# A change to a kernel

A Trainium2 kernel in Tile. Each change is traced through the code before it is run; then its result is given, and at the end why.

## The inputs

The reference program's inputs, by name, type and shape:

~~~text
x: float32 [4, 512, 256]
ctx_1024: float32 [4, 1024, 256]
mask_BxSxS2_bf1: bool [4, 512, 1024]
L0_xattn_w_sim: float32 [768]
L0_xattn_b_sim: float32 [1]
L0_xattn_W_qv: float32 [1024, 256]
L0_xattn_b_qv: float32 [256]
L0_ffn_gate_w: float32 [12, 256]
L0_ffn_expert_bias: float32 [12]
L0_ffn_w1: float32 [8, 512, 256]
L0_ffn_w2: float32 [8, 256, 512]
L1_xattn_Wq: float32 [256, 256]
L1_xattn_Wkv: float32 [256, 512]
L1_xattn_Wo: float32 [256, 256]
L1_ffn_Wg: float32 [256, 8]
L1_ffn_alpha: float32 [8]
L1_ffn_ln_w: float32 [8, 256]
L1_ffn_ln_b: float32 [8, 256]
L1_ffn_fc1_w: float32 [8, 256, 1024]
L1_ffn_fc1_b: float32 [8, 1024]
L1_ffn_fc2_w: float32 [8, 1024, 256]
L1_ffn_fc2_b: float32 [8, 256]
~~~

## The kernel

This version passes the check below.

~~~python
from contextlib import ExitStack
import concourse.bass as bass
import concourse.tile as tile
from concourse import mybir
from concourse.masks import make_identity, make_upper_triangular
from concourse._compat import with_exitstack
F32 = mybir.dt.float32
BF16 = mybir.dt.bfloat16
I32 = mybir.dt.int32
U8 = mybir.dt.uint8
AF = mybir.ActivationFunctionType
ALU = mybir.AluOpType
AX = mybir.AxisListType
PSUM = bass.MemoryType.PSUM
P = 128
NB = 4
S = 512
NT = S // P
M = 1024
NJ = M // P
D = 256
NC = D // P
NH = 4
HD = 64
EX = 8
ET0 = 12
FF0 = 512
FF1 = 1024
EPS = 1e-5
REGION = NB * S
ROW = D + 2
TILES = NB * S * 2 // P + EX - 1
RING = 3
W1ROW = NC * FF1 + 2 * NC + FF1 // P
ATT_SCALE = 0.125
MASKED = 3.0e38
LEAST = -1.0e38
TAKEN = -3.0e38
GROUPS = ((28, 32), (35, 37))
@with_exitstack
def two_layers(ctx: ExitStack, tc: tile.TileContext, io, out):
    nc = tc.nc
    const = ctx.enter_context(tc.tile_pool(name="const", bufs=1))
    res = ctx.enter_context(tc.tile_pool(name="res", bufs=1))
    k8 = ctx.enter_context(tc.tile_pool(name="k8", bufs=6))
    big = ctx.enter_context(tc.tile_pool(name="big", bufs=2))
    k4 = ctx.enter_context(tc.tile_pool(name="k4", bufs=12))
    sm = ctx.enter_context(tc.tile_pool(name="sm", bufs=4))
    ps_s = ctx.enter_context(tc.tile_pool(name="ps_s", bufs=2, space=PSUM))
    ps_t = ctx.enter_context(tc.tile_pool(name="ps_t", bufs=2, space=PSUM))
    ps_m = ctx.enter_context(tc.tile_pool(name="ps_m", bufs=2, space=PSUM))
    dram = ctx.enter_context(tc.tile_pool(name="dram", bufs=1, space=bass.MemoryType.DRAM))
    def t8(shape, name, dt=F32):
        return k8.tile(shape, dt, tag="k8", name=name)
    def t4(shape, name, dt=F32):
        return k4.tile(shape, dt, tag="k4", name=name)
    def tbig(name):
        return big.tile([P, NJ, S], F32, tag="big", name=name)
    def tsmall(shape, tag, dt=F32):
        return sm.tile(shape, dt, tag=tag, name=tag, bufs=2 if tag[:3] in ("rt_", "tp_", "tt_") else None)
    def score_ps(name):
        return ps_s.tile([P, 2, 512], F32, tag="s", name=name)
    def tr_ps(name):
        return ps_t.tile([P, 512], F32, tag="t", name=name)
    def mm_ps(name):
        return ps_m.tile([P, 512], F32, tag="m", name=name)
    ident = const.tile([P, P], F32, tag="ident", name="ident")
    make_identity(nc, ident)
    ones = const.tile([P, P], F32, tag="ones", name="ones")
    nc.gpsimd.memset(ones, 1.0)
    eps = const.tile([P, 1], F32, tag="eps", name="eps")
    nc.gpsimd.memset(eps, EPS)
    desc_i = const.tile([P, ET0], I32, tag="desc_i", name="desc_i")
    nc.gpsimd.iota(desc_i, [[-1, ET0]], base=ET0, channel_multiplier=0)
    desc = const.tile([P, ET0], F32, tag="desc", name="desc")
    nc.gpsimd.tensor_copy(desc, desc_i)
    before = const.tile([P, P], F32, tag="before", name="before")
    make_upper_triangular(nc, before, 1.0, diag=False)
    token_i = const.tile([P, NB * NT + 1], I32, tag="token_i", name="token_i")
    nc.gpsimd.iota(token_i, [[P, NB * NT + 1]], base=0, channel_multiplier=1)
    token = const.tile([P, NB * NT + 1], F32, tag="token", name="token")
    nc.gpsimd.tensor_copy(token, token_i)
    spare = token[:, NB * NT : NB * NT + 1]
    spare_neg = const.tile([P, 1], F32, tag="spare_neg", name="spare_neg")
    nc.gpsimd.tensor_scalar(spare_neg, spare, -1.0, None, ALU.mult)
    base_i = const.tile([P, ET0], I32, tag="base_i", name="base_i")
    nc.gpsimd.iota(base_i, [[REGION, ET0]], base=0, channel_multiplier=0)
    base = const.tile([P, ET0], F32, tag="base", name="base")
    nc.gpsimd.tensor_copy(base, base_i)
    tile_i = const.tile([P, TILES], I32, tag="tile_i", name="tile_i")
    nc.gpsimd.iota(tile_i, [[1, TILES]], base=0, channel_multiplier=0)
    tile_f = const.tile([P, TILES], F32, tag="tile_f", name="tile_f")
    nc.gpsimd.tensor_copy(tile_f, tile_i)
    rows = dram.tile([EX * REGION, ROW], F32, tag="rows", name="rows")
    acc = dram.tile([NB * S + P, D], F32, tag="acc", name="acc")
    ys = dram.tile([2 * NB * S, D], F32, tag="ys", name="ys")
    zeros = t4([P, ROW], "zeros")
    nc.gpsimd.memset(zeros, 0.0)
    nc.gpsimd.dma_start(out=acc[NB * S :, :], in_=zeros[:, 0:D])
    def after(a, b, why):
        info = mybir.DependencyInfo(mybir.DependencyClass.Sync, mybir.DependencyReason.DATA)
        tc.add_manual_dep(a.ins, b.ins.name, info, reason=why)
    def small(name, shape, src, queue=nc.sync):
        t = const.tile(shape, F32, tag=name, name=name)
        queue.dma_start(out=t, in_=src)
        return t
    nc.scalar.activation(const.tile([P, 1], F32, tag="root", name="root"), eps, AF.Sqrt, bias=eps)
    x = []
    ctxT = []
    ctxn = {}
    def load_ctxn(b):
        t = t8([P, NJ, D], f"ctxn_{b}")
        nc.sync.dma_start(out=t, in_=io["ctx"][b].rearrange("(j p) d -> p j d", p=P))
        ctxn[b] = t
    def load_x(b):
        t = res.tile([P, NT, D], F32, tag=f"x{b}", name=f"x_{b}")
        nc.sync.dma_start(out=t, in_=io["x"][b].rearrange("(t p) d -> p t d", p=P))
        x.append(t)
    def load_ctxT(b):
        t = res.tile([P, NC, M], F32, tag=f"ctxT{b}", name=f"ctxT_{b}")
        ctxT.append(t)
        return nc.sync.dma_start(out=t, in_=io["ctxT"][b].rearrange("(c p) m -> p c m", p=P))
    load_x(0)
    wsim = small("wsim", [P, 3, NC], io["w_sim"], nc.scalar)
    bsim = small("bsim", [P, 1], io["b_sim"].partition_broadcast(P), nc.scalar)
    bqv = small("bqv", [P, D], io["b_qv"].partition_broadcast(P), nc.gpsimd)
    wsim_row = small("wsim_row", [P, D], io["w_sim_row"].partition_broadcast(P), nc.gpsimd)
    load_ctxT(0)
    load_x(1)
    load_ctxn(0)
    wqv = t8([P, 8, D], "wqv")
    nc.sync.dma_start(out=wqv, in_=io["W_qv"].rearrange("(k p) d -> p k d", p=P))
    load_ctxT(1)
    for b in range(2, NB):
        load_x(b)
        last_load = load_ctxT(b)
    gate_w = small("gate_w", [P, NC, ET0], io["gate_wT"].rearrange("(c p) e -> p c e", p=P))
    gate_b = small("gate_b", [ET0, 1], io["expert_bias"])
    wg = small("wg", [P, NC, EX], io["Wg"].rearrange("(c p) e -> p c e", p=P))
    alpha = small("alpha", [P, EX], io["alpha"].partition_broadcast(P))
    fc2b = small("fc2b", [EX, D], io["fc2_b"])
    wq = small("wq", [P, NC, D], io["Wq"].rearrange("(c p) n -> p c n", p=P))
    wkv = small("wkv", [P, NC, 2 * D], io["Wkv"].rearrange("(c p) n -> p c n", p=P))
    wo = small("wo", [P, NC, D], io["Wo"].rearrange("(c p) n -> p c n", p=P))
    fills = []
    for e in range(EX):
        i = nc.gpsimd.dma_start(
            out=rows[e * REGION : (e + 1) * REGION, :].rearrange("(p k) r -> p k r", p=P),
            in_=zeros.unsqueeze(1).to_broadcast([P, REGION // P, ROW]),
        )
        after(i, last_load, "the first loads go before")
        fills.append(i)
    ys_fill = nc.gpsimd.dma_start(
        out=ys[:, :].rearrange("(p k) d -> p k d", p=P),
        in_=zeros[:, 0:D].unsqueeze(1).to_broadcast([P, 2 * NB * S // P, D]),
    )
    after(ys_fill, last_load, "the first loads go before")
    def layernorm(src, name):
        st = tsmall([P, NT, 6], "ln_st")
        mv = tsmall([P, NT, 2], "ln_mv")
        for t in range(NT):
            nc.vector.bn_stats(out=st[:, t, :], in_=src[:, t, :])
            nc.vector.bn_aggr(out=mv[:, t, :], in_=st[:, t, :])
        sd = tsmall([P, NT], "ln_sd")
        nc.scalar.activation(sd, mv[:, :, 1], AF.Sqrt, bias=eps)
        rs = tsmall([P, NT], "ln_rs")
        nc.vector.reciprocal(rs, sd)
        dst = t4([P, NT, D], name)
        for t in range(NT):
            nc.vector.tensor_scalar(
                dst[:, t, :], src[:, t, :], mv[:, t, 0:1], rs[:, t : t + 1], ALU.subtract, ALU.mult
            )
        return dst
    def transposed(src, name):
        for c in range(NC):
            pt = tr_ps(f"{name}_{c}")
            for t in range(NT):
                nc.tensor.transpose(pt[:, bass.ts(t, P)], src[:, t, bass.ts(c, P)], ident)
            yield c, pt
    def to_sbuf(dst, src, name):
        for c, pt in transposed(src, name):
            if c % 2 == 0:
                nc.vector.tensor_copy(dst[:, c, :], pt)
            else:
                nc.scalar.copy(dst[:, c, :], pt)
        return dst
    def softmax_exp(dst, src, scale, negmax):
        tot = tsmall([P, 1], "sx_tot")
        nc.scalar.activation(dst, src, AF.Exp, bias=negmax, scale=scale, accum_out=tot)
        rt = tsmall([P, 1], "sx_rt")
        nc.vector.reciprocal(rt, tot)
        nc.vector.tensor_scalar(dst, dst, rt, None, ALU.mult)
    def turn_probs(dst, p, t, name):
        for g in range(2):
            pt = tr_ps(f"{name}_{g}")
            for j in range(4):
                nc.tensor.transpose(pt[:, bass.ts(j, P)], p[:, bass.ts(4 * g + j, P)], ident)
            d = dst[:, 4 * g : 4 * g + 4, bass.ts(t, P)]
            s = pt.rearrange("p (j n) -> p j n", n=P)
            if g == 0:
                nc.vector.tensor_copy(d, s)
            else:
                nc.scalar.copy(d, s)
    def sim_prep(b):
        xn = layernorm(x[b], f"xn0_{b}")
        eT = t4([P, NC, S], f"eT_{b}")
        qT = t4([P, NC, S], f"q0T_{b}")
        for c, pt in transposed(xn, f"eTp_{b}"):
            nc.vector.tensor_copy(eT[:, c, :], pt)
            nc.vector.tensor_scalar(
                qT[:, c, :], eT[:, c, :], wsim[:, 2, c : c + 1], wsim[:, 1, c : c + 1], ALU.mult, ALU.add
            )
        negmax = tsmall([P, NT], "s0_negmax")
        r = tsmall([P, NT], "s0_r")
        for t in range(NT):
            junk = t4([P, D], f"junk_{b}_{t}")
            nc.vector.tensor_tensor_reduce(
                junk, xn[:, t, :], wsim_row, 1.0, 0.0, ALU.mult, ALU.add, r[:, t : t + 1]
            )
        nc.gpsimd.tensor_tensor(x[b], x[b], bqv.unsqueeze(1).to_broadcast([P, NT, D]), ALU.add)
        return dict(b=b, xn=xn, eT=eT, qT=qT, negmax=negmax, r=r)
    def sim_scores(st, t):
        b = st["b"]
        sp = score_ps(f"s0_{b}_{t}")
        for c in range(NC):
            for h in range(2):
                nc.tensor.matmul(
                    sp[:, h, :], st["qT"][:, c, bass.ts(t, P)], ctxT[b][:, c, bass.ts(h, 512)],
                    start=(c == 0), stop=(c == NC - 1),
                )
        spf = sp.rearrange("p h n -> p (h n)")
        nm = st["negmax"][:, t : t + 1]
        nc.vector.tensor_reduce(nm, spf, AX.X, ALU.max, negate=True)
        p = t4([P, M], f"p0_{b}_{t}")
        softmax_exp(p, spf, 1.0, nm)
        return p
    def sim_finish(st):
        b, xn, eT, aT = st["b"], st["xn"], st["eT"], st["aT"]
        mx = tsmall([P, NT], "b0_mx")
        nc.vector.scalar_tensor_tensor(mx, st["r"], bsim, st["negmax"], ALU.add, ALU.subtract)
        m1 = tsmall([P, 1], "b0_m1")
        nc.vector.tensor_reduce(m1, mx, AX.X, ALU.max)
        gp = tr_ps(f"g0_{b}")
        nc.tensor.transpose(gp[0:1, 0:P], m1, ident)
        g = tsmall([1, 1], "b0_g")
        nc.vector.tensor_reduce(g, gp[0:1, 0:P], AX.X, ALU.max, negate=True)
        hq = t4([P, NC, S], f"hqT_{b}")
        eh = t4([P, NC, S], f"ehT_{b}")
        def attend(c):
            op = mm_ps(f"hq_{b}_{c}")
            for j in range(NJ):
                nc.tensor.matmul(
                    op, ctxn[b][:, j, bass.ts(c, P)], aT[:, j, :], start=(j == 0), stop=(j == NJ - 1)
                )
            nc.scalar.copy(hq[:, c, :], op)
            nc.vector.tensor_tensor(eh[:, c, :], op, eT[:, c, :], ALU.mult)
        attend(0)
        yield
        bp = tr_ps(f"gb0_{b}")
        nc.tensor.matmul(bp[:, 0:1], ones[0:1, :], g, start=True, stop=True)
        gb = tsmall([P, 1], "b0_gb")
        nc.vector.tensor_copy(gb, bp[:, 0:1])
        eb = tsmall([P, NT], "b0_eb")
        es = tsmall([P, 1], "b0_es")
        nc.scalar.activation(eb, mx, AF.Exp, bias=gb, accum_out=es)
        attend(1)
        yield
        hp = tr_ps(f"hc0_{b}")
        nc.tensor.matmul(hp[0:1, D : D + 1], es, ones[:, 0:1], start=True, stop=True)
        for t in range(NT):
            nc.tensor.matmul(
                hp[0:1, 0:D], eb[:, t : t + 1], xn[:, t, :], start=(t == 0), stop=(t == NT - 1)
            )
        rt = tsmall([1, 1], "b0_rt")
        nc.vector.reciprocal(rt, hp[0:1, D : D + 1])
        hr = sm.tile([1, D], F32, tag="b0_hr", name=f"b0_hr_{b}", bufs=1)
        nc.vector.tensor_scalar(hr, hp[0:1, 0:D], rt, None, ALU.mult)
        ops = {}
        def products(t, k, last):
            if not last:
                ops[t] = mm_ps(f"hcq_{b}_{t}")[:, 0:D]
            op = ops[t]
            for c in range(NC):
                for i, (l, w) in enumerate(k):
                    nc.tensor.matmul(
                        op, l[:, c, bass.ts(t, P)], w(c), start=(not last and c == 0 and i == 0),
                        stop=(last and c == NC - 1),
                    )
        late = [(hq, lambda c: wqv[:, 2 + c, :]), (eh, lambda c: wqv[:, 4 + c, :])]
        for t in range(2):
            products(t, late, False)
        yield
        hp = tr_ps(f"hcc0_{b}")
        for c in range(NC):
            nc.tensor.matmul(hp[:, c : c + 1], hr[:, bass.ts(c, P)], ones[0:1, 0:1], start=True, stop=True)
        hc = tsmall([P, NC], "b0_hc")
        nc.vector.tensor_copy(hc, hp[:, 0:NC])
        weff = sm.tile([P, NC, D], F32, tag="weff", name=f"weff_{b}", bufs=1)
        for c in range(NC):
            nc.vector.scalar_tensor_tensor(
                weff[:, c, :], wqv[:, 6 + c, :], hc[:, c : c + 1], wqv[:, c, :], ALU.mult, ALU.add
            )
        for t in range(NT):
            if t >= 2:
                products(t, late, False)
            products(t, [(eT, lambda c: weff[:, c, :])], True)
            nc.vector.tensor_tensor(x[b][:, t, :], ops[t], x[b][:, t, :], ALU.add)
        yield
    def layer0_attention():
        st, ps, routes = {0: sim_prep(0)}, {}, []
        def scores(b, t):
            ps[t] = sim_scores(st[b], t)
        def turns(b, t):
            if t == 0:
                st[b]["aT"] = tbig(f"a0T_{b}")
            turn_probs(st[b]["aT"], ps.pop(t), t, f"a0t_{b}_{t}")
        load_ctxn(1)
        scores(0, 0)
        scores(0, 1)
        turns(0, 0)
        scores(0, 2)
        turns(0, 1)
        scores(0, 3)
        st[1] = sim_prep(1)
        turns(0, 2)
        turns(0, 3)
        for b in range(NB):
            more = b + 1 < NB
            fin = sim_finish(st[b])
            next(fin)
            if more:
                scores(b + 1, 0)
            if routes:
                next(routes[-1])
            next(fin)
            if more:
                scores(b + 1, 1)
            next(fin)
            if more:
                turns(b + 1, 0)
            next(fin)
            r = route_steps(L0, b)
            routes.append(r)
            next(r)
            if more:
                scores(b + 1, 2)
                turns(b + 1, 1)
                scores(b + 1, 3)
                if b + 2 < NB:
                    load_ctxn(b + 2)
                    st[b + 2] = sim_prep(b + 2)
                turns(b + 1, 2)
                next(r)
                next(r)
                turns(b + 1, 3)
                next(r)
        return r
    def ctx_room(k, shape, name):
        return res.tile(shape, F32, tag=f"ctxT{k}", name=name)
    def mha_kv(b):
        kT = ctx_room(0, [P, NC, M], "kT_2") if b == 2 else t8([P, NC, M], f"kT_{b}")
        for n in range(NC):
            for h in range(2):
                op = mm_ps(f"k_{b}_{n}_{h}")
                for c in range(NC):
                    nc.tensor.matmul(
                        op, wkv[:, c, bass.ts(n, P)], ctxT[b][:, c, bass.ts(h, 512)],
                        start=(c == 0), stop=(c == NC - 1),
                    )
                if h == 0:
                    nc.scalar.copy(kT[:, n, bass.ts(h, 512)], op)
                else:
                    nc.vector.tensor_copy(kT[:, n, bass.ts(h, 512)], op)
        v = ctx_room(1, [P, NJ, D], "v_2") if b == 2 else t8([P, NJ, D], f"v_{b}")
        for g in range(NJ // 2):
            op = mm_ps(f"v_{b}_{g}")
            for k in range(2):
                for c in range(NC):
                    nc.tensor.matmul(
                        op[:, bass.ts(k, D)], ctxT[b][:, c, bass.ts(2 * g + k, P)], wkv[:, c, D : 2 * D],
                        start=(c == 0), stop=(c == NC - 1),
                    )
            d = v[:, 2 * g : 2 * g + 2, :].rearrange("p j n -> p (j n)")
            if g % 2 == 0:
                nc.vector.tensor_copy(d, op)
            else:
                nc.scalar.copy(d, op)
        return dict(b=b, kT=kT, v=v)
    def mha_q(st):
        b = st["b"]
        mask = t4([P, NT, M], f"mask_{b}", U8)
        nc.gpsimd.dma_start(out=mask, in_=io["mask"][b].rearrange("(t p) m -> p t m", p=P))
        xn = layernorm(x[b], f"xn2_{b}")
        yield
        xT = to_sbuf(t4([P, NC, S], f"xn2T_{b}"), xn, f"xn2Tp_{b}")
        yield
        qT = t4([P, NC, S], f"q2T_{b}")
        for n in range(NC):
            op = mm_ps(f"q_{b}_{n}")
            for c in range(NC):
                nc.tensor.matmul(
                    op, wq[:, c, bass.ts(n, P)], xT[:, c, :], start=(c == 0), stop=(c == NC - 1)
                )
            if n == 0:
                nc.vector.tensor_copy(qT[:, n, :], op)
            else:
                nc.scalar.copy(qT[:, n, :], op)
        st.update(qT=qT, mask=mask)
        yield
    def mha_scores(st, n, t):
        b = st["b"]
        if n == 0:
            if t == 0:
                st["mbias"] = t8([P, NT, M], f"mbias_{b}", BF16)
            nc.vector.tensor_scalar(
                st["mbias"][:, t, :], st["mask"][:, t, :], 1.0, MASKED, ALU.subtract, ALU.mult
            )
        sps = [score_ps(f"s2_{b}_{n}_{t}_{r}") for r in range(2)]
        for k in range(2):
            for r in range(2):
                at = slice(r * HD, r * HD + HD)
                nc.tensor.matmul(
                    sps[r][:, k, :], st["qT"][at, n, bass.ts(t, P)], st["kT"][at, n, bass.ts(k, 512)],
                    start=True, stop=True,
                )
        ps = []
        tot = sm.tile([P, 2], F32, tag="s2_tot", name=f"s2_tot_{b}_{n}_{t}", bufs=6)
        for r in range(2):
            p = t4([P, M], f"p2_{b}_{n}_{t}_{r}")
            nm = tsmall([P, 1], "s2_nm")
            nc.vector.tensor_tensor_reduce(
                p, sps[r].rearrange("p h n -> p (h n)"), st["mbias"][:, t, :],
                -ATT_SCALE, -ATT_SCALE * LEAST, ALU.add, ALU.min, nm,
            )
            nc.scalar.activation(p, p, AF.Exp, bias=nm, scale=-1.0, accum_out=tot[:, r : r + 1])
            ps.append(p)
        nc.vector.reciprocal(tot, tot)
        return ps, tot
    def mha_turn(aT, p, name, ev):
        for g in range(2):
            pt = tr_ps(f"{name}_{g}")
            for j in range(4):
                nc.tensor.transpose(pt[:, bass.ts(j, P)], p[:, bass.ts(4 * g + j, P)], ident)
            d = aT[:, 512 * g : 512 * g + 512]
            if ev + g == 0:
                nc.vector.tensor_copy(d, pt)
            else:
                nc.scalar.copy(d, pt)
    def mha_turns(st, n, t, ps):
        b = st["b"]
        aT = tbig(f"a2T_{b}_{n}_{t}").rearrange("p (r k) s -> p r (k s)", r=2)
        for r, p in enumerate(ps):
            yield aT
            mha_turn(aT[:, r, :], p, f"a2t_{b}_{n}_{t}_{r}", r)
        yield
    def mha_values(st, n, t, aT, tot):
        b = st["b"]
        op2 = mm_ps(f"o_{b}_{n}_{t}")
        op = op2[:, 0:P]
        rs = sm.tile([P, 2, HD], F32, tag="s2_rs", name=f"s2_rs_{b}_{n}_{t}", bufs=3)
        nc.gpsimd.tensor_copy(rs, tot.unsqueeze(2).to_broadcast([P, 2, HD]))
        for j in range(NJ):
            for r in range(2):
                nc.tensor.matmul(
                    op[r * HD : r * HD + HD, :], st["v"][:, j, bass.ts(2 * n + r, HD)], aT[:, r, bass.ts(j, P)],
                    start=(j == 0), stop=(j == NJ - 1),
                )
        if n == 0:
            st["oT"] = sm.tile([P, NC, P], F32, tag="oT", name=f"oT_{b}_{t}", bufs=1)
        nc.tensor.transpose(op2[:, P : 2 * P], rs.rearrange("p r h -> p (r h)"), ident)
        rT = sm.tile([P, P], F32, tag="s2_rT", name=f"s2_rT_{b}_{n}_{t}", bufs=2)
        nc.scalar.copy(rT, op2[:, P : 2 * P])
        nc.vector.tensor_tensor(st["oT"][:, n, :], op, rT, ALU.mult)
    def mha_out(st, t):
        b = st["b"]
        op = mm_ps(f"wo_{b}_{t}")[:, 0:D]
        for c in range(NC):
            nc.tensor.matmul(op, st["oT"][:, c, :], wo[:, c, :], start=(c == 0), stop=(c == NC - 1))
        nc.vector.tensor_tensor(x[b][:, t, :], op, x[b][:, t, :], ALU.add)
    def layer1_attention(sts):
        units = []
        for _ in mha_q(sts[0]):
            pass
        for b in range(NB):
            units += [(b, t, n) for t in range(NT) for n in range(NC)]
        ps, aTs = {}, {}
        route, queries = None, None
        for i in range(len(units) + 4):
            if i < len(units):
                b, t, n = units[i]
                ps[i] = mha_scores(sts[b], n, t)
            if 0 <= i - 2 < len(units):
                b, t, n = units[i - 2]
                turns = mha_turns(sts[b], n, t, ps[i - 2][0])
                aTs[i - 2] = next(turns)
                next(turns)
            if 0 <= i - 4 < len(units):
                b, t, n = units[i - 4]
                if n == NC - 1:
                    mha_out(sts[b], t)
            if 0 <= i - 3 < len(units):
                b, t, n = units[i - 3]
                mha_values(sts[b], n, t, aTs.pop(i - 3), ps.pop(i - 3)[1])
            if route:
                next(route, None)
            if queries:
                next(queries, None)
            if 0 <= i - 2 < len(units):
                next(turns)
            b = i // (2 * NT) + 1
            if b < NB and i % (2 * NT) == 2:
                queries = mha_q(sts[b] if b in sts else sts.setdefault(b, mha_kv(b)))
                next(queries)
            b, k = divmod(i - 11, 2 * NT)
            if k == 0 and 0 <= b < NB:
                route = route_steps(L1, b)
                next(route)
        for _ in route:
            pass
    def top2(lg, ne, pick):
        shape = [P, NT, ne]
        by_e = desc[:, ET0 - ne :].unsqueeze(1).to_broadcast(shape)
        def over(v):
            return v.unsqueeze(2).to_broadcast(shape)
        m = []
        l = lg
        for k in range(2):
            mk = tsmall([P, NT], f"tp_m{k}")
            nc.vector.tensor_reduce(mk, l, AX.X, ALU.max)
            o = pick[:, k]
            nc.vector.tensor_tensor(o, l, over(mk), ALU.is_equal)
            nc.vector.tensor_tensor(o, o, by_e, ALU.mult)
            at = tsmall([P, NT], f"tp_at{k}")
            nc.vector.tensor_reduce(at, o, AX.X, ALU.max)
            nc.vector.tensor_tensor(o, o, over(at), ALU.is_equal)
            m.append(mk)
            if k == 0:
                l = tsmall(shape, "tp_l")
                nc.vector.scalar_tensor_tensor(l, o, TAKEN, lg, ALU.mult, ALU.add)
        d = tsmall([P, NT], "tp_d")
        nc.vector.tensor_tensor(d, m[1], m[0], ALU.subtract)
        e = tsmall([P, NT], "tp_e")
        nc.scalar.activation(e, d, AF.Exp)
        den = tsmall([P, NT], "tp_den")
        nc.vector.tensor_scalar(den, e, 1.0, None, ALU.add)
        w = tsmall([P, 2, NT], "tp_w")
        nc.vector.reciprocal(w[:, 0], den)
        nc.vector.tensor_tensor(w[:, 1], e, w[:, 0], ALU.mult)
        return w
    class Layer:
        def __init__(self, n, ne, nf, w, bias):
            self.n, self.ne, self.nf, self.w, self.bias = n, ne, nf, w, bias
            self.run = []
            self.state = {}
    L0 = Layer(0, ET0, FF0 // P, gate_w, gate_b)
    L1 = Layer(1, EX, FF1 // P, wg, None)
    scatters, row_loads, y_stores = [], [], []
    def route_norm(L, b):
        st = tsmall([P, NT, 6], "ln_st")
        mv = tsmall([P, NT, 2], "ln_mv")
        for t in range(NT):
            nc.vector.bn_stats(out=st[:, t, :], in_=x[b][:, t, :])
            nc.vector.bn_aggr(out=mv[:, t, :], in_=st[:, t, :])
        sd = tsmall([P, NT], "ln_sd")
        nc.scalar.activation(sd, mv[:, :, 1], AF.Sqrt, bias=eps)
        rs = tsmall([P, NT], "ln_rs")
        nc.vector.reciprocal(rs, sd)
        buf = t8([P, 2, NT, ROW], f"rowbuf{L.n}_{b}")
        if L.n == 0:
            xn = buf[:, 0, :, 0:D]
        else:
            xn = t4([P, NT, D], f"xn3_{b}")
            v2 = tsmall([P, NT], "rt_v2")
            nc.vector.tensor_tensor(v2, mv[:, :, 1], rs, ALU.mult)
            nc.vector.tensor_tensor(v2, v2, rs, ALU.mult)
            sd2 = tsmall([P, NT], "rt_sd2")
            nc.scalar.activation(sd2, v2, AF.Sqrt, bias=eps)
            rz = tsmall([P, NT], "rt_rz")
            nc.vector.reciprocal(rz, sd2)
        for t in range(NT):
            nc.vector.tensor_scalar(
                xn[:, t, :], x[b][:, t, :], mv[:, t, 0:1], rs[:, t : t + 1], ALU.subtract, ALU.mult
            )
        for k in range(2):
            for t in range(NT):
                if L.n == 1:
                    nc.gpsimd.tensor_scalar(buf[:, k, t, 0:D], xn[:, t, :], rz[:, t : t + 1], None, ALU.mult)
                elif k == 1:
                    nc.gpsimd.tensor_copy(buf[:, 1, t, 0:D], xn[:, t, :])
            at = token[:, b * NT : (b + 1) * NT]
            if L.n == 0 and k == 1:
                nc.gpsimd.tensor_scalar(buf[:, k, :, D], at, float(NB * S), None, ALU.add)
            else:
                nc.gpsimd.tensor_copy(buf[:, k, :, D], at)
        L.state[b] = dict(xn=xn, buf=buf)
    def route_steps(L, b):
        ne = L.ne
        route_norm(L, b)
        yield
        if L.n == 1:
            yield
        xT = to_sbuf(t4([P, NC, S], f"xn{L.n}rT_{b}"), L.state[b]["xn"], f"xn{L.n}rTp_{b}")
        yield
        lt_ps = mm_ps(f"lgT{L.n}_{b}")[0:ne, :]
        for c in range(NC):
            nc.tensor.matmul(lt_ps, L.w[:, c, :], xT[:, c, :], start=(c == 0), stop=(c == NC - 1))
        lt = t4([ET0, S], f"lgTs{L.n}_{b}")[0:ne, :]
        if L.bias is not None:
            nc.vector.tensor_scalar(lt, lt_ps, L.bias, None, ALU.add)
        else:
            nc.vector.tensor_copy(lt, lt_ps)
        yield
        lgp = mm_ps(f"lg{L.n}_{b}")[:, 0 : NT * ne].rearrange("p (t e) -> p t e", e=ne)
        for t in range(NT):
            nc.tensor.transpose(lgp[:, t, :], lt[:, bass.ts(t, P)], ident[0:ne, 0:ne])
        lg = tsmall([P, NT, ne], "rt_lg")
        nc.vector.tensor_copy(lg, lgp)
        st = L.state.pop(b)
        buf, xn = st["buf"], st["xn"]
        shape = [P, 2, NT, ne]
        pick = tsmall(shape, "rt_pick")
        w = top2(lg, ne, pick)
        cnt = tsmall([P, NT, ne], "rt_cnt")
        nc.vector.tensor_tensor(cnt, pick[:, 0], pick[:, 1], ALU.add)
        yield
        if L.n == 1:
            yield
        pp = mm_ps(f"pos{L.n}_{b}")
        at_ps = pp[:, 0 : NT * ne].rearrange("p (t e) -> p t e", e=ne)
        tot = pp[:, NT * ne : 2 * NT * ne].rearrange("p (t e) -> p t e", e=ne)
        nc.tensor.matmul(at_ps, before, cnt, start=True, stop=True)
        nc.tensor.matmul(tot, ones, cnt, start=True, stop=True)
        r = const.tile([P, NT + 1, ne], F32, tag=f"run{L.n}{b}", name=f"run{L.n}_{b}")
        nc.vector.tensor_copy(r[:, 0, :], L.run[b - 1] if b else base[:, 0:ne])
        for t in range(NT):
            nc.vector.tensor_tensor(r[:, t + 1, :], tot[:, t, :], r[:, t, :], ALU.add)
        L.run.append(r[:, NT, :])
        at = tsmall([P, NT, ne], "rt_atp")
        nc.vector.tensor_tensor(at, at_ps, r[:, 0:NT, :], ALU.add)
        tmp = tsmall(shape, "rt_tmp")
        nc.vector.tensor_tensor(tmp, pick, at.unsqueeze(1).to_broadcast(shape), ALU.mult)
        pos = tsmall([P, 2, NT], "rt_pos")
        nc.vector.tensor_reduce(pos, tmp, AX.X, ALU.add)
        pos_i = tsmall([P, 2, NT], "rt_posi", I32)
        nc.vector.tensor_copy(pos_i, pos)
        wk = tsmall([P, 2, NT], "rt_wk")
        if L.n == 0:
            nc.vector.tensor_copy(buf[:, :, :, D + 1], w)
            nc.vector.tensor_reduce(wk, pick[:, :, :, EX:], AX.X, ALU.add)
            nc.vector.tensor_tensor(wk, wk, w, ALU.mult)
            wz = tsmall([P, NT], "rt_wz")
            nc.vector.tensor_tensor(wz, wk[:, 0], wk[:, 1], ALU.add)
        else:
            al = alpha.unsqueeze(1).unsqueeze(1).to_broadcast(shape)
            tmp2 = tsmall(shape, "rt_tmp2")
            nc.vector.tensor_tensor(tmp2, pick, al, ALU.mult)
            nc.vector.tensor_reduce(wk, tmp2, AX.X, ALU.add)
            nc.vector.tensor_tensor(wk, wk, w, ALU.mult)
            nc.vector.tensor_copy(buf[:, :, :, D + 1], wk)
        for k in range(2):
            for t in range(NT):
                i = nc.gpsimd.indirect_dma_start(
                    out=rows[:, :],
                    out_offset=bass.IndirectOffsetOnAxis(ap=pos_i[:, k, t : t + 1], axis=0),
                    in_=buf[:, k, t, :], in_offset=None,
                    bounds_check=EX * REGION - 1, oob_is_err=False,
                )
                if scatters:
                    tc.declare_no_dep(i.ins, group="rows", reason="no two tokens have the same row")
                for f in fills + row_loads:
                    after(i, f, "the rows are filled, and those of the other layer read, before")
                tc.add_to_no_dep_group("rows", i.ins)
                scatters.append(i)
        if L.n == 0:
            for t in range(NT):
                xs = x[b][:, t, :]
                nc.vector.scalar_tensor_tensor(xs, xn[:, t, :], wz[:, t : t + 1], xs, ALU.mult, ALU.add)
            yield
            return
        nc.vector.tensor_tensor(pick, pick, wk.unsqueeze(3).to_broadcast(shape), ALU.mult)
        comb = tsmall([P, NT, EX], "rt_comb")
        nc.vector.tensor_tensor(comb, pick[:, 0], pick[:, 1], ALU.add)
        yield
        cp = tr_ps(f"cT_{b}")
        for k in range(NT):
            nc.tensor.transpose(cp[0:EX, bass.ts(k, P)], comb[:, k, :], ident)
        cT = t4([EX, S], f"combT_{b}")
        nc.scalar.copy(cT, cp[0:EX, :])
        yield
        for k in range(0, NT, 2):
            op = mm_ps(f"b2_{b}_{k}")
            for j in range(2):
                nc.tensor.matmul(
                    op[:, bass.ts(j, D)], cT[:, bass.ts(k + j, P)], fc2b, start=True, stop=True
                )
            xs = x[b][:, k : k + 2, :]
            nc.vector.tensor_tensor(xs, op.rearrange("p (j d) -> p j d", d=D), xs, ALU.add)
        nc.sync.dma_start(out=acc[b * S : (b + 1) * S, :].rearrange("(t p) d -> p t d", p=P), in_=x[b])
        yield
    def tile_table(L):
        lim = L.run[NB - 1][:, 0:EX]
        big_shape = [P, TILES, EX]
        n = tsmall([P, EX], "tt_n")
        nc.vector.tensor_tensor(n, lim, base[:, 0:EX], ALU.subtract)
        nc.vector.tensor_scalar(n, n, float(P - 1), None, ALU.add)
        n_i = tsmall([P, EX], "tt_ni", I32)
        nc.vector.tensor_copy(n_i, n)
        nc.vector.tensor_scalar(n_i, n_i, 7, None, ALU.logical_shift_right)
        nt = tsmall([P, EX], "tt_nt")
        nc.vector.tensor_copy(nt, n_i)
        c = tsmall([P, EX], "tt_c")
        nc.vector.tensor_copy(c[:, 0:1], nt[:, 0:1])
        for e in range(1, EX):
            nc.vector.tensor_tensor(c[:, e : e + 1], c[:, e - 1 : e], nt[:, e : e + 1], ALU.add)
        past = t4(big_shape, f"tt_past{L.n}")
        nc.vector.tensor_tensor(
            past, c.unsqueeze(1).to_broadcast(big_shape), tile_f.unsqueeze(2).to_broadcast(big_shape), ALU.is_le
        )
        ef = const.tile([P, TILES], F32, tag="tt_ef", name=f"tt_ef{L.n}")
        nc.vector.tensor_reduce(ef, past, AX.X, ALU.add)
        nc.vector.tensor_scalar(ef, ef, float(EX - 1), None, ALU.min)
        step = tsmall([P, EX], "tt_step")
        nc.vector.tensor_scalar(step, nt, float(-P), float(REGION), ALU.mult, ALU.add)
        tmp = t4(big_shape, f"tt_tmp{L.n}")
        nc.vector.tensor_tensor(tmp, past, step.unsqueeze(1).to_broadcast(big_shape), ALU.mult)
        off = const.tile([P, TILES], F32, tag="tt_off", name=f"tt_off{L.n}")
        nc.vector.tensor_reduce(off, tmp, AX.X, ALU.add)
        nc.vector.scalar_tensor_tensor(off, tile_f, float(P), off, ALU.mult, ALU.add)
        tab = const.tile([P, 3, TILES], I32, tag="tab", name=f"tab{L.n}")
        nc.vector.tensor_copy(tab[:, 0, :], ef)
        nc.vector.tensor_scalar(tab[:, 1, :], off, float(EX * REGION - P), None, ALU.min)
        nc.vector.tensor_scalar(tab[:, 2, 0:RING], ef[:, 0:RING], 0.0, None, ALU.not_equal)
        nc.vector.tensor_tensor(tab[:, 2, RING:], ef[:, RING:], ef[:, 0 : TILES - RING], ALU.not_equal)
        dl = tsmall([P, EX], "tt_dl")
        nc.vector.tensor_tensor(dl[:, 0 : EX - 1], lim[:, 1:], lim[:, 0 : EX - 1], ALU.subtract)
        nc.vector.tensor_scalar(dl[:, EX - 1 :], lim[:, EX - 1 :], -1.0, None, ALU.mult)
        nc.vector.tensor_tensor(tmp, past, dl.unsqueeze(1).to_broadcast(big_shape), ALU.mult)
        left = const.tile([P, TILES], F32, tag="tt_left", name=f"tt_left{L.n}")
        nc.vector.tensor_reduce(left, tmp, AX.X, ALU.add)
        nc.vector.tensor_tensor(left, left, off, ALU.subtract)
        nc.vector.tensor_scalar(left, left, lim[:, 0:1], None, ALU.add)
        valid = const.tile([P, TILES], F32, tag="tt_valid", name=f"tt_valid{L.n}")
        nc.vector.tensor_scalar(valid, left, token[:, 0:1], None, ALU.is_gt)
        aside = const.tile([P, TILES], F32, tag="tt_aside", name=f"tt_aside{L.n}")
        if L.n == 0:
            past_ys = float(2 * NB * S)
            nc.vector.tensor_scalar(aside, valid, -past_ys, past_ys, ALU.mult, ALU.add)
        else:
            nc.vector.tensor_scalar(aside, valid, spare_neg, spare, ALU.mult, ALU.add)
        total = const.tile([1, 1], I32, tag="tt_total", name=f"tt_total{L.n}")
        nc.vector.tensor_copy(total, c[0:1, EX - 1 :])
        return tab, valid, aside, total
    def ring_slots(L):
        slots = []
        if L.n == 0:
            for s in range(RING):
                if s % 2 == 0:
                    t = tbig(f"w0s_{s}").rearrange("p (h w) n -> p h (w n)", w=2)
                h = 2 * (s % 2)
                slots.append((t[:, h, :], t[:, h + 1, :]))
        else:
            for s in range(RING):
                w1 = res.tile([P, W1ROW], F32, tag=f"ctxT{s}", name=f"w1s_{s}")
                w2 = t8([P, FF1 // P * D], f"w2s_{s}")
                slots.append((w1, w2))
        for s in range(RING):
            for part in range(2):
                ring_load(L, slots[s], part, slice(0, 1))
        return slots
    def ring_load(L, slot, part, e, **kw):
        src = io[f"w{part + 1}p{L.n}"][e].rearrange("a p f -> p (a f)")
        nc.sync.dma_start(out=slot[part], in_=src, **kw)
    def moe(L, slots):
        nf, n = L.nf, L.n
        ff = nf * P
        tab, valid, aside, total = tile_table(L)
        rts, tos, hTs, aTs, regs = {}, {}, {}, {}, {}
        def reg(k, i, hi):
            return nc.values_load(
                tab[0:1, k, i : i + 1], engines=[mybir.EngineType.SP], min_val=0, max_val=hi,
                skip_runtime_bounds_check_because="the table is clamped to this range where it is made",
            )
        def load_rows(i):
            rt = t4([P, ROW], f"row{n}_{i}")
            ld = nc.sync.dma_start(out=rt, in_=rows[bass.ds(reg(1, i, EX * REGION - P), P), :])
            for sc in scatters:
                after(ld, sc, "a tile's rows come from any of them")
            row_loads.append(ld)
            rts[i] = rt
        def load_w(i, part):
            if part == 0:
                regs[i] = (reg(0, i, EX - 1), reg(2, i, 1))
            e, chg = regs[i]
            ring_load(L, slots[i % RING], part, bass.ds(e, 1), cond=chg, bounds_check="skip_entire_dma")
        def turn(i):
            w1 = slots[i % RING][0]
            to = sm.tile([P, 1], I32, tag="to", name=f"to{n}_{i}", bufs=6)
            nc.vector.scalar_tensor_tensor(
                to, rts[i][:, D : D + 1], valid[:, i : i + 1], aside[:, i : i + 1], ALU.mult, ALU.add
            )
            tos[i] = to
            pt = tr_ps(f"ht{n}_{i}")
            hT = t4([P, NC, P], f"hT{n}_{i}")
            for c in range(NC):
                nc.tensor.transpose(pt[:, bass.ts(c, P)], rts[i][:, bass.ts(c, P)], ident)
            if n == 0:
                nc.vector.tensor_copy(hT.rearrange("p c n -> p (c n)"), pt[:, 0:D])
            else:
                for c in range(NC):
                    at = NC * ff + c
                    nc.vector.tensor_scalar(
                        hT[:, c, :], pt[:, bass.ts(c, P)], w1[:, at : at + 1], w1[:, at + NC : at + NC + 1],
                        ALU.mult, ALU.add,
                    )
            hTs[i] = hT
        def up(i):
            w1 = slots[i % RING][0]
            hT = hTs.pop(i)
            hp = score_ps(f"hp{n}_{i}")
            aT = t4([P, nf, P], f"aT{n}_{i}") if n == 0 else tbig(f"aT{n}_{i}")[:, :, 0:P]
            for f in range(nf):
                o = hp[:, f // 4, bass.ts(f % 4, P)]
                for c in range(NC):
                    nc.tensor.matmul(
                        o, w1[:, c * ff + f * P : c * ff + f * P + P], hT[:, c, :],
                        start=(c == 0), stop=(c == NC - 1),
                    )
            if n == 0:
                nc.scalar.activation(aT.rearrange("p f n -> p (f n)"), hp[:, 0, :], AF.Silu)
            else:
                for f in range(nf):
                    at = NC * ff + 2 * NC + f
                    nc.scalar.activation(
                        aT[:, f, :], hp[:, f // 4, bass.ts(f % 4, P)], AF.Gelu_apprx_tanh, bias=w1[:, at : at + 1]
                    )
            aTs[i] = aT
        def down(i):
            w2 = slots[i % RING][1]
            aT = aTs.pop(i)
            rt = rts.pop(i)
            to = tos.pop(i)
            op = mm_ps(f"y{n}_{i}")[:, 0:D]
            for f in range(nf):
                nc.tensor.matmul(
                    op, aT[:, f, :], w2[:, f * D : f * D + D], start=(f == 0), stop=(f == nf - 1)
                )
            y = t4([P, D], f"yw{n}_{i}")
            nc.vector.tensor_scalar(y, op, rt[:, D + 1 : D + 2], None, ALU.mult)
            where = bass.IndirectOffsetOnAxis(ap=to[:, 0:1], axis=0)
            if n == 0:
                st = nc.gpsimd.indirect_dma_start(
                    out=ys[:, :], out_offset=where, in_=y, in_offset=None,
                    bounds_check=2 * NB * S - 1, oob_is_err=False,
                )
                if y_stores:
                    tc.declare_no_dep(st.ins, group="ys", reason="no two tiles have the same row")
                    after(st, ys_fill, "the rows are filled before")
                tc.add_to_no_dep_group("ys", st.ins)
                y_stores.append(st)
            else:
                nc.gpsimd.indirect_dma_start(
                    out=acc[:, :], out_offset=where, in_=y, in_offset=None,
                    bounds_check=NB * S + P - 1, oob_is_err=True, compute_op=ALU.add,
                )
        def run(lo, hi, at=None):
            for i in range(lo, min(lo + 2, hi)):
                load_rows(i)
            for i in range(lo, min(lo + RING, hi)):
                for part in range(2):
                    load_w(i, part)
            turn(lo)
            for i in range(lo, hi + 1):
                if i < hi:
                    if i + 2 < hi:
                        load_rows(i + 2)
                    up(i)
                    if i + RING < hi:
                        load_w(i + RING, 0)
                    if i + 1 < hi:
                        turn(i + 1)
                if i > lo:
                    down(i - 1)
                    if i - 1 + RING < hi:
                        load_w(i - 1 + RING, 1)
                if i == at:
                    used.append(
                        nc.values_load(
                            total[0:1, 0:1], engines=None, min_val=0, max_val=TILES,
                            skip_runtime_bounds_check_because="at most TILES: one tile of each expert is not full",
                        )
                    )
        def rest(k):
            if k == len(GROUPS[n]):
                return
            lo = GROUPS[n][k]
            with tc.If(used[0] > lo):
                run(lo, GROUPS[n][k + 1] if k + 1 < len(GROUPS[n]) else TILES)
                rest(k + 1)
        used = []
        run(0, GROUPS[n][0], 8)
        rest(0)
    def layer0_experts(route):
        slots = ring_slots(L0)
        sts = {0: mha_kv(0)}
        for _ in route:
            pass
        sts[1] = mha_kv(1)
        moe(L0, slots)
        sts[2] = mha_kv(2)
        for b in range(NB):
            y = t8([P, 2, NT, D], f"yb_{b}")
            for k in range(2):
                at = (k * NB + b) * S
                ld = nc.sync.dma_start(out=y[:, k], in_=ys[at : at + S, :].rearrange("(t p) d -> p t d", p=P))
                for i in y_stores:
                    after(ld, i, "a token's rows come from any of them")
            for k in range(2):
                nc.vector.tensor_tensor(x[b], y[:, k], x[b], ALU.add)
        return sts
    def layer1_experts():
        moe(L1, ring_slots(L1))
        nc.sync.dma_start(
            out=out.rearrange("b s d -> (b s) d").rearrange("(q r) d -> q (r d)", q=16),
            in_=acc[0 : NB * S, :].rearrange("(q r) d -> q (r d)", q=16),
        )
    with tc.manual_schedule(engines={mybir.EngineType.PE}):
        route = layer0_attention()
        with tc.manual_schedule(engines={mybir.EngineType.SP}):
            sts = layer0_experts(route)
        layer1_attention(sts)
        with tc.manual_schedule(engines={mybir.EngineType.SP}):
            layer1_experts()
def _layouts(i):
    import numpy as np
    def a(name):
        return np.asarray(i[name])
    def cols(v):
        v = v.reshape(*v.shape[:-1], v.shape[-1] // P, P)
        return np.moveaxis(v, -1, 0)
    def chunks(v):
        e, r, n = v.shape
        return v.reshape(e, r // P, P, n).transpose(0, 2, 1, 3).reshape(e, P, r // P * n)
    ctx = a("ctx_1024")
    return {
        "x": a("x"),
        "ctx": ctx,
        "ctxT": ctx.transpose(0, 2, 1),
        "mask": a("mask_BxSxS2_bf1").view(np.uint8),
        "w_sim": cols(a("L0_xattn_w_sim").reshape(3, D)),
        "b_sim": a("L0_xattn_b_sim"),
        "W_qv": a("L0_xattn_W_qv"),
        "b_qv": a("L0_xattn_b_qv"),
        "w_sim_row": a("L0_xattn_w_sim")[0:D],
        "gate_wT": a("L0_ffn_gate_w").T,
        "expert_bias": a("L0_ffn_expert_bias").reshape(ET0, 1),
        "w1p0": chunks(a("L0_ffn_w1").transpose(0, 2, 1)),
        "w2p0": chunks(a("L0_ffn_w2").transpose(0, 2, 1)),
        "Wq": a("L1_xattn_Wq"),
        "Wkv": a("L1_xattn_Wkv"),
        "Wo": a("L1_xattn_Wo"),
        "Wg": a("L1_ffn_Wg"),
        "alpha": a("L1_ffn_alpha"),
        "w1p1": np.concatenate(
            [
                chunks(a("L1_ffn_fc1_w")),
                chunks(a("L1_ffn_ln_w")[:, :, None]),
                chunks(a("L1_ffn_ln_b")[:, :, None]),
                chunks(a("L1_ffn_fc1_b")[:, :, None]),
            ],
            axis=2,
        ),
        "w2p1": chunks(a("L1_ffn_fc2_w")),
        "fc2_b": a("L1_ffn_fc2_b"),
    }
def kernel(**inputs):
    import numpy as np
    import concourse.bacc as bacc
    from concourse.bass_utils import run_bass_kernel_spmd
    nc = bacc.Bacc("TRN2", target_bir_lowering=False, num_devices=1)
    arrays, io = {}, {}
    for name, v in _layouts(inputs).items():
        v = np.ascontiguousarray(v)
        arrays[f"in_{name}"] = v
        io[name] = nc.dram_tensor(f"in_{name}", v.shape, mybir.dt.from_np(v.dtype), kind="ExternalInput").ap()
    out = nc.dram_tensor("out", (NB, S, D), F32, kind="ExternalOutput").ap()
    with tile.TileContext(nc) as tc:
        two_layers(tc, io, out)
    r = run_bass_kernel_spmd(nc, [arrays], core_ids=[0])
    return r.results[0]["out"]
~~~

## The check

Each version is built for the chip and then run in the instruction-level simulator with its race detector on. The run must end, and the outputs must be finite and agree with the reference within bounds. A version can fail by a data race, a semaphore race, a deadlock, NaN or inf, wrong values, a read of memory that it has not written, or a refusal by the build. The simulator fills memory that was never written with NaN and refuses most reads of bytes that still belong to an earlier tile. Tile gives a tile its slot at its first write; tiles of one tag take their slots in the order in which the code first writes them, while other ready work may be reordered; a deadlock over slots is found when the kernel is built.

## Change 1, to the kernel above

~~~diff
--- before.py
+++ after.py
@@ -201,8 +201,10 @@
                 nc.vector.tensor_copy(d, s)
             else:
                 nc.scalar.copy(d, s)
-    def sim_prep(b):
-        xn = layernorm(x[b], f"xn0_{b}")
+    def sim_norm(b):
+        return dict(b=b, xn=layernorm(x[b], f"xn0_{b}"))
+    def sim_prep(st):
+        b, xn = st["b"], st["xn"]
         eT = t4([P, NC, S], f"eT_{b}")
         qT = t4([P, NC, S], f"q0T_{b}")
         for c, pt in transposed(xn, f"eTp_{b}"):
@@ -210,15 +212,17 @@
             nc.vector.tensor_scalar(
                 qT[:, c, :], eT[:, c, :], wsim[:, 2, c : c + 1], wsim[:, 1, c : c + 1], ALU.mult, ALU.add
             )
-        negmax = tsmall([P, NT], "s0_negmax")
+        nc.gpsimd.tensor_tensor(x[b], x[b], bqv.unsqueeze(1).to_broadcast([P, NT, D]), ALU.add)
+        st.update(eT=eT, qT=qT, negmax=tsmall([P, NT], "s0_negmax"))
+    def sim_rows(st):
+        b, xn = st["b"], st["xn"]
         r = tsmall([P, NT], "s0_r")
         for t in range(NT):
             junk = t4([P, D], f"junk_{b}_{t}")
             nc.vector.tensor_tensor_reduce(
                 junk, xn[:, t, :], wsim_row, 1.0, 0.0, ALU.mult, ALU.add, r[:, t : t + 1]
             )
-        nc.gpsimd.tensor_tensor(x[b], x[b], bqv.unsqueeze(1).to_broadcast([P, NT, D]), ALU.add)
-        return dict(b=b, xn=xn, eT=eT, qT=qT, negmax=negmax, r=r)
+        st["r"] = r
     def sim_scores(st, t):
         b = st["b"]
         sp = score_ps(f"s0_{b}_{t}")
@@ -307,54 +311,63 @@
             nc.vector.tensor_tensor(x[b][:, t, :], ops[t], x[b][:, t, :], ALU.add)
         yield
     def layer0_attention():
-        st, ps, routes = {0: sim_prep(0)}, {}, []
+        st, ps = {0: sim_norm(0)}, {}
         def scores(b, t):
             ps[t] = sim_scores(st[b], t)
         def turns(b, t):
             if t == 0:
                 st[b]["aT"] = tbig(f"a0T_{b}")
             turn_probs(st[b]["aT"], ps.pop(t), t, f"a0t_{b}_{t}")
+        def step():
+            if route is not None:
+                next(route)
+        sim_prep(st[0])
+        st[1] = sim_norm(1)
         load_ctxn(1)
         scores(0, 0)
         scores(0, 1)
+        sim_rows(st[0])
         turns(0, 0)
         scores(0, 2)
         turns(0, 1)
         scores(0, 3)
-        st[1] = sim_prep(1)
+        sim_prep(st[1])
         turns(0, 2)
         turns(0, 3)
+        route = None
         for b in range(NB):
             more = b + 1 < NB
             fin = sim_finish(st[b])
             next(fin)
+            if b + 2 < NB:
+                st[b + 2] = sim_norm(b + 2)
+            step()
             if more:
                 scores(b + 1, 0)
-            if routes:
-                next(routes[-1])
             next(fin)
+            step()
             if more:
                 scores(b + 1, 1)
             next(fin)
+            step()
             if more:
                 turns(b + 1, 0)
             next(fin)
-            r = route_steps(L0, b)
-            routes.append(r)
-            next(r)
             if more:
+                sim_rows(st[b + 1])
                 scores(b + 1, 2)
                 turns(b + 1, 1)
                 scores(b + 1, 3)
                 if b + 2 < NB:
                     load_ctxn(b + 2)
-                    st[b + 2] = sim_prep(b + 2)
+                    sim_prep(st[b + 2])
+            step()
+            if more:
                 turns(b + 1, 2)
-                next(r)
-                next(r)
                 turns(b + 1, 3)
-                next(r)
-        return r
+            route = route_steps(L0, b)
+            next(route)
+        return route
     def ctx_room(k, shape, name):
         return res.tile(shape, F32, tag=f"ctxT{k}", name=name)
     def mha_kv(b):
@@ -370,7 +383,7 @@
                 if h == 0:
                     nc.scalar.copy(kT[:, n, bass.ts(h, 512)], op)
                 else:
-                    nc.vector.tensor_copy(kT[:, n, bass.ts(h, 512)], op)
+                    copied = nc.vector.tensor_copy(kT[:, n, bass.ts(h, 512)], op)
         v = ctx_room(1, [P, NJ, D], "v_2") if b == 2 else t8([P, NJ, D], f"v_{b}")
         for g in range(NJ // 2):
             op = mm_ps(f"v_{b}_{g}")
@@ -385,7 +398,7 @@
                 nc.vector.tensor_copy(d, op)
             else:
                 nc.scalar.copy(d, op)
-        return dict(b=b, kT=kT, v=v)
+        return dict(b=b, kT=kT, v=v, copied=copied)
     def mha_q(st):
         b = st["b"]
         mask = t4([P, NT, M], f"mask_{b}", U8)
@@ -477,14 +490,14 @@
         for c in range(NC):
             nc.tensor.matmul(op, st["oT"][:, c, :], wo[:, c, :], start=(c == 0), stop=(c == NC - 1))
         nc.vector.tensor_tensor(x[b][:, t, :], op, x[b][:, t, :], ALU.add)
-    def layer1_attention(sts):
+    def layer1_attention(sts, queries):
         units = []
-        for _ in mha_q(sts[0]):
+        for _ in queries:
             pass
         for b in range(NB):
             units += [(b, t, n) for t in range(NT) for n in range(NC)]
         ps, aTs = {}, {}
-        route, queries = None, None
+        route = None
         for i in range(len(units) + 4):
             if i < len(units):
                 b, t, n = units[i]
@@ -915,8 +928,13 @@
                 for i in y_stores:
                     after(ld, i, "a token's rows come from any of them")
             for k in range(2):
-                nc.vector.tensor_tensor(x[b], y[:, k], x[b], ALU.add)
-        return sts
+                engine = nc.vector if b < 2 else nc.gpsimd
+                i = engine.tensor_tensor(x[b], y[:, k], x[b], ALU.add)
+                after(i, sts[2]["copied"], "the copies of the keys are not held up by a transfer")
+            if b == 0:
+                queries = mha_q(sts[0])
+                next(queries)
+        return sts, queries
     def layer1_experts():
         moe(L1, ring_slots(L1))
         nc.sync.dma_start(
@@ -926,8 +944,8 @@
     with tc.manual_schedule(engines={mybir.EngineType.PE}):
         route = layer0_attention()
         with tc.manual_schedule(engines={mybir.EngineType.SP}):
-            sts = layer0_experts(route)
-        layer1_attention(sts)
+            sts, queries = layer0_experts(route)
+        layer1_attention(sts, queries)
         with tc.manual_schedule(engines={mybir.EngineType.SP}):
             layer1_experts()
 def _layouts(i):
~~~

### Trace

1. The hunks, in the diff's order.
   - `sim_prep` is split into `sim_norm` (k4 tile `xn0`, `ln_*` tiles), `sim_prep(st)` (k4 `eT`, `q0T`, the `x[b]` add, the `s0_negmax` handle) and `sim_rows` (`s0_r`, four k4 `junk` tiles).
   - `layer0_attention` is reordered. `route_steps(L0, b)` is started at the end of trip b, and its later parts are driven by `step()` during trip b+1. This touches tags k4, k8, `t`, `m`, `s`, `rt_*`.
   - `mha_kv` keeps the last vector copy of the keys as `copied`.
   - `layer1_attention` takes `queries` as an argument.
   - In `layer0_experts` the adds into `x[b]` go to `nc.gpsimd` for b = 2, 3, each with an `after` on `sts[2]["copied"]`; `mha_q(sts[0])` is begun after the add for b = 0.
   - The call site passes `queries` on.

2. Names first. Is `st["r"]` set before `sim_finish` reads it? `sim_rows(st[0])` runs before the loop. `sim_rows(st[b + 1])` runs in trip b, and `sim_finish(st[b + 1])` is first advanced in trip b+1. `negmax` is only a handle in `sim_prep`; `sim_scores` writes its four columns before `sim_finish`. The closure `step` reads `route`, which `route = None` sets before the first call. These close.

3. Does `x[b]` keep its meaning? `sim_norm(b)` reads it before the `bqv` add in `sim_prep(st[b])`, since `sim_norm` comes earlier in the code for every b. `st[2] = sim_norm(2)` is made in trip 0 and `sim_prep(st[2])` comes later in that trip. The values are as before.

4. k4 has 12 slots. By the end of the prologue the possible holders are `zeros`, `xn0_0`, `eT_0`, `q0T_0`, `xn0_1`, four `p0` tiles, `eT_1` and `q0T_1`. That is 11, before counting releases by `turns`, and the `junk` tiles had come and gone earlier. In trip 0, `hqT_0` and `ehT_0` follow the last turn of batch 0 in the code, so the four `p0` slots and `q0T_0` come back. No shortage appears there.

5. k8 has 6 slots. In trip 1 the holders are `wqv`, `ctxn_2`, `ctxn_3`, `rowbuf0_0` until its scatters, and then `rowbuf0_1`: 5. This fits.

6. How many parts does a layer-0 route have, and which falls where? With `L.n == 0` the yields come after: (1) `route_norm`; (2) `xT = to_sbuf(...)`; (3) `lt_ps` and `lt`; (4) `lgp`, `top2`, `cnt`; (5) positions, scatters and the `x[b]` update. The `next(route)` at the end of trip b consumes part 1. Trip b+1 has four `step()` calls, consuming parts 2, 3, 4 and 5. So the generator is complete before the next is made, and `L.run[b - 1]` exists. The counting is right.

7. The PSUM tags need the same walk. `ps_m` has `bufs=2`, tag `m`, one bank each. The `m` tiles in trip b = 1, in code order:
   - `next(fin)` no. 1: `attend(0)` writes `hq_1_0`; its release needs the scalar copy and the vector product.
   - `step()` no. 1: part 2 uses `tr_ps` only.
   - `next(fin)` no. 2: `attend(1)` writes `hq_1_1`.
   - `step()` no. 2: part 3 writes `lgT0_0`, read by one vector instruction.
   - `next(fin)` no. 3: `for t in range(2): products(t, late, False)` executes `ops[t] = mm_ps(f"hcq_{b}_{t}")[:, 0:D]`, so `hcq_1_0` and `hcq_1_1` are written, then `yield`.
   - `step()` no. 3: part 4 executes `lgp = mm_ps(f"lg{L.n}_{b}")...` and four `nc.tensor.transpose(lgp[:, t, :], ...)` for `lg0_0`.

8. Are both `hcq` tiles still held when `lg0_0` wants a slot? `products(t, late, False)` passes `last=False`, so its matmuls have `stop=False` and nothing evacuates them. The remaining accesses are in the fourth part of `sim_finish`: `products(t, [(eT, lambda c: weff[:, c, :])], True)` and `nc.vector.tensor_tensor(x[b][:, t, :], ops[t], x[b][:, t, :], ALU.add)`. These come with `next(fin)` no. 4, which the code puts after `step()` no. 3 and `turns(b + 1, 0)`. A tile's release depends on all its accessors, so both slots of tag `m` are held at that point.

9. Could the scheduler run the closing matmuls of `hcq_1_0` ahead of the transposes into `lg0_0`? All of `layer0_attention()` runs under `tc.manual_schedule(engines={mybir.EngineType.PE})`, which by its name and use keeps TensorE in written order. The body of that builder call is not printed, so this rests on the name. With it, the transposes into `lg0_0` stand ahead of the matmuls that finish `hcq_1_0`. The transposes wait for an `m` slot, the slot waits for the vector add, the add waits for the later matmuls, and those wait behind the transposes. The cycle is closed.

10. Is there a third `m` buffer, or can the two share a bank? `tc.tile_pool(name="ps_m", bufs=2, space=PSUM)` gives two. The tags add up to 2 × 2 banks for `s`, 2 for `t` and 2 for `m`, which is 8, the whole of PSUM; the Trainium skill's page "PSUM — Partial Sum Buffer" gives 8 banks of 2 KiB per partition. Nothing is left over.

11. Was the old order free of this? Between the third and the fourth `next(fin)` it had only `turns(b + 1, 0)`, which uses tag `t`. The part with `lgp` was the last `next(r)` of trip b, after the fourth `next(fin)` had evacuated `ops`. So the shift of the route into the next trip is what introduces the cycle. In trip 0 `route` is `None`, and `step()` no. 3 does nothing, so trip 1 is the first to meet it. Trips 2 and 3 would repeat it.

12. The remaining places. `engine.tensor_tensor(x[b], y[:, k], x[b], ALU.add)` on GpSimd has only SBUF fp32 operands, and the page "PSUM — Partial Sum Buffer" forbids that engine only PSUM. `copied` is the n = 1, h = 1 copy of `mha_kv(2)`, which precedes the adds in code and does not read `x`, so that edge runs forwards. `mha_q(sts[0])` is advanced after both adds into `x[0]`, and its `mask` and `xn2_0` take two k4 slots after the expert tiles. No fault shows there.

13. Weighing: there is one fault, a slot cycle on tag `m` in trip b = 1, between `hcq_1_0`/`hcq_1_1` and `lg0_0`. It does not depend on timing once TensorE follows the written order, and slot cycles are found at build, before any value is computed. The forecast is a deadlock reported by the build.

Verdict before the run: it deadlocks (chance of passing: 4 in 100).

### Result

The version deadlocked.

~~~text
DeadlockException: Deadlock detected!
Tile lg0_0_740 (needed by I-741, InstMatmult from kernel.py::628) is waiting for a slot of tag 'm' of pool 'ps_m' (bufs=2); all of that tag's slots are held by hcq_1_0_730, hcq_1_1_735.
If the tiles on a line above must be live at the same time, raise bufs= for their tag or give some of them another tag.
  line 1004, in kernel: with tile.TileContext(nc) as tc:
~~~

## Trying a fix

Steps 7 to 9 found this fault. The message's `lg0_0_740`, needed by I-741, is the tile of the fourth route part; its holders `hcq_1_0_730` and `hcq_1_1_735` are the open groups there, filling `ps_m` with `bufs=2`. The third `step()` must precede the third `next(fin)`.

~~~diff
--- before.py
+++ after.py
@@ -349,6 +349,6 @@
             if more:
                 scores(b + 1, 1)
+            step()
             next(fin)
-            step()
             if more:
                 turns(b + 1, 0)
~~~

`lg0_0` now takes its slot after `hq_1_0` and `hq_1_1`, whose readers need no later matmul, and its copy into `rt_lg` frees the slot for `hcq_1_1`. Nothing of tag `m` then stands between the third and fourth parts of `sim_finish`; `pos0_0` still follows the evacuation. The four steps per trip are unchanged, and k4 peaks near 12 of 12. The remaining risk is a second fault hidden in the expert stage, such as the new ordering edges on the GpSimd adds. Chance of passing: 88 in 100.

The patched version passed the check.

The pass confirms that the slot cycle is gone and that nothing behind it stops the check; the patched version was not run on a chip. The patch cures the fault and keeps the change, giving up only the fourth route part's place behind the third `next(fin)`. "must precede" is too strong: by the code, a place after the fourth `next(fin)` would also clear the open tiles.

## Why change 1 failed

The rule is Tile's: a tile's release depends on all its accessors, so a slot returns only after the tile's last access. TensorE's written order, read from the name `manual_schedule`, then keeps the closing matmuls from passing the transposes.

Before the change, the `lgp` part was the last `next(r)` of a trip, after the fourth `next(fin)` had read out both tiles.

On a chip. The build stops while the instructions are being ordered, so no program exists and nothing reaches a chip.

The trace in hindsight. Steps 7 to 9 decided it; the message names the waiting tile and the two holders of steps 7 and 8.

Step 5 is false in its list, "the holders are `wqv`, `ctxn_2`, `ctxn_3`, `rowbuf0_0`": `ctxn_1` is missing, and `attend` reads it in trip 1. Recounted, `wqv`, `ctxn_1`, `ctxn_2` and `rowbuf0_0` hold four slots early in the trip. After `attend(1)` it is at most `wqv`, `ctxn_2`, `ctxn_3` and both row buffers, so five of six still holds.

Step 9 rested on the name of `manual_schedule`, whose body is not printed; both results agree with that reading. The repeat in trips 2 and 3 (step 11) was never reached in the failing version, and the patched version no longer has that order.

To carry over. When a generator's step is moved between two parts of another generator on an engine kept in written order, list, for each tag that the moved step writes, the tiles still open across that yield whose last access waits for a later instruction of that engine. Compare their number, plus the most tiles of that tag that the moved step needs live at once, with the `bufs` of the tag.
